# A change to a kernel

A Trainium2 kernel in raw Bass. Each change is traced through the code before it is run; then its result is given, and at the end why.

## The inputs

The reference program's inputs, by name, type and shape:

~~~text
x: float32 [625, 512]
src: int32 [10625]
dst: int32 [10625]
edge_type_3: int32 [10625]
node_type_3: int32 [625]
L0_gnn_W_rel: float32 [3, 512, 512]
L0_gnn_b_rel: float32 [3, 512]
L0_gnn_W_self: float32 [3, 512, 512]
L0_gnn_b_self: float32 [3, 512]
L0_mix_Wqkv: float32 [1536, 512]
L0_mix_temperature: float32 [8, 1, 1]
L0_mix_Wproj: float32 [512, 512]
L0_mix_bproj: float32 [512]
L0_ffn_switch_w: float32 [16, 512]
L0_ffn_switch_b: float32 [16]
L0_ffn_expert_w: float32 [16, 512, 512]
L0_ffn_expert_b: float32 [16, 512]
~~~

## The kernel

This version passes the check below. Parts that the changes do not touch are left out, as marked.

~~~python
import concourse.bass as bass
from concourse import mybir
from contextlib import ExitStack
def gps_layer_kernel(
    nc: bass.Bass,
    x: bass.AP,
    src: bass.AP,
    dst: bass.AP,
    edge_type: bass.AP,
    node_type: bass.AP,
    W_rel: bass.AP,
    b_rel: bass.AP,
    W_self: bass.AP,
    b_self: bass.AP,
    Wqkv: bass.AP,
    temperature: bass.AP,
    Wproj: bass.AP,
    bproj: bass.AP,
    switch_w: bass.AP,
    switch_b: bass.AP,
    expert_w: bass.AP,
    expert_b: bass.AP,
    out: bass.AP,
):
    F32, F16, I32, U32 = mybir.dt.float32, mybir.dt.float16, mybir.dt.int32, mybir.dt.uint32
    ALU = mybir.AluOpType
    ACT = mybir.ActivationFunctionType
    AX = mybir.AxisListType
    P = 128
    N, D = x.shape
    NE = src.shape[0]
    R = W_rel.shape[0]
    NTY = W_self.shape[0]
    H = temperature.shape[0]
    DH = D // H
    EX = switch_w.shape[0]
    CAP = int(1.2 * N / EX)
    NT = (N + P - 1) // P
    TAIL = N - (NT - 1) * P
    NP = NT * P
    KC = D // P
    HP = D // P
    EPS = 1e-5
    WS = 256.0
    RS = 1.0 / WS
    WIN = 32
    NW = NP // WIN
    WT = NW // NT
    J = 5
    GE = J * P
    NG = -(-NE // GE)
    NG += NG % 2
    EPAD = NG * GE
    EC = 85
    EP = NE // EC
    assert EP * EC == NE and EP <= P and NE + GE <= EPAD
    NOKEY = 5000.0
    CS = 48
    HALF = 64
    NBT = EX // 2
    EH = EX // 2
    assert CAP <= CS and EH * CS <= D
    OOB = 100000
    ctx = ExitStack()
    with ctx:
        def sb(name, shape, dt):
            return ctx.enter_context(nc.sbuf_tensor(name, shape, dt))
        def sem(name):
            return ctx.enter_context(nc.semaphore(name))
        NSTAGE, NSPLIT = 3, 4
        x_sb = sb("x_sb", [P, NT, D], F32)
# ... lines 72 to 81 left out
        qnT = early[:, 7680:10240].rearrange("p (g n) -> p g n", g=HP)
# ... lines 83 to 88 left out
        NY = 4
# ... lines 90 to 92 left out
        Pm = xs[:, 0:HP, :]
# ... lines 94 to 98 left out
            .rearrange("p (k e c) -> p k e c", k=KC, e=EX)
        attnT = sb("attnT", [P, HP, P], F32)
        ksumB = xs[:, NT - 1, :]
        k_sum = xs[:, NT - 2, :]
        pre = at_sb[:].rearrange("p t n -> p (t n)").bitcast(F32)
        edges = pre[:, 0:4 * EC].bitcast(I32).rearrange("p (a c) -> p a c", a=4)
        ef = pre[:, 4 * EC:8 * EC].rearrange("p (a c) -> p a c", a=4)
        cmp = pre[:, 8 * EC:10 * EC].rearrange("p (a c) -> p a c", a=2)
        padk = pre[0:1, 10 * EC:10 * EC + EPAD - NE]
        ident = sb("ident", [P, P], F32)
        onesf = sb("onesf", [P, P], F32)
        ones16 = sb("ones16", [P, P], F16)
        tri16 = sb("tri16", [P, P], F16)
        iota_s = sb("iota_s", [P, EX * CS], F16)
        iota_d = sb("iota_d", [P, R, NP], F16)
        iota_e = sb("iota_e", [P, EX], F32)
        sel_rel = sb("sel_rel", [P, R, P], F16)
        sel_row = sb("sel_row", [P, NTY + 1, P], F16)
        brow = sb("brow", [P, D], F32)
        brow_hi = sb("brow_hi", [P, D], F16)
        brow_lo = sb("brow_lo", [P, D], F16)
        temp = sb("temp", [P, HP], F32)
        swb = sb("swb", [P, EX], F32)
        sw_sb = sb("sw_sb", [EX, D], F32)
        swT = sb("swT", [P, KC, EX], F32)
        cnt = sb("cnt", [P, NW], F32)
        lim = sb("lim", [1, NW + 4], F32)
        num = sb("num", [1, NW], F32)
        limi = sb("limi", [1, NW + 1], I32)
        wkeys = sb("wkeys", [P, NW, 2, J], F32)
        gkeys = sb("gkeys", [P, 2, NG, J], F32)
# ... lines 130 to 142 left out
        tbank = [ctx.enter_context(nc.psum_tensor(f"tbank{i}", [P, KC, P], F32)) for i in range(3)]
        mbank = [ctx.enter_context(nc.psum_tensor(f"mbank{i}", [P, D], F32)) for i in range(3)]
        abank = [ctx.enter_context(nc.psum_tensor(f"abank{i}", [P, D], F32)) for i in range(2)]
        key_dram = nc.dram_tensor("key_scratch", (2, EPAD), F32, kind="Internal").ap()
        owner_dram = nc.dram_tensor("owner_scratch", (NBT * P, 2), F32, kind="Internal").ap()
        EXPERTS = [f"e{e}" for e in range(EX)]
        MATS = ["k", "v", "q", "r0", "p", "r1", "r2", "s0", "s1", "s2"] + EXPERTS
        def turns(m):
            return [("turn", m, kc) for kc in range(KC)]
        def directs(m):
            return [("direct", m, h) for h in range(2)]
        def tiles(kind, *rest):
            return [(kind, *rest, t) for t in range(NT)]
        def weave(main, between):
            done, mixed = 0, []
            for i, task in enumerate(main):
                upto = min(len(between), -(-len(between) * (i + 1) // (len(main) - 1)))
                mixed += [task] + between[done:upto]
                done = upto
            return mixed
        def expert(e):
            return [("ex", e, kc) for kc in range(KC)]
        AHEAD = 9
        V = turns("v")
        TASKS = [("norm", 0)] + turns("k") + [("norm", 1), ("norm", 2), ("x", 0), ("norm", 3), ("norm", 4), ("x", 1)]
# ... lines 168 to 181 left out
        AGGPARTS = 5
        BATCHES = [(0, 2), (2, NT)]
# ... lines 184 to 203 left out
        def dispatch(half):
            return [("dp", half, part, kc) for kc in range(KC) for part in range(2)]
# ... lines 206 to 214 left out
            def __init__(self, banks, name):
                self.banks, self.readers, self.first = banks, [], {}
                self.filled, self.act, self.dve = sem(name + "_filled"), sem(name + "_act"), sem(name + "_dve")
            def add(self, task, readers):
                self.first[task] = len(self.readers)
                self.readers.append(readers)
            def bank(self, task):
                return self.banks[self.first[task] % len(self.banks)]
            def count(self, u, reader):
                return sum(reader in r for r in self.readers[:u + 1])
            def wait_filled(self, eng, task):
                eng.wait_ge(self.filled, self.first[task] + 1)
            def wait_act(self, eng, task):
                eng.wait_ge(self.act, self.count(self.first[task], "A"))
            def wait_free(self, eng, task):
                u = self.first[task] - len(self.banks)
                if u >= 0:
                    self.wait_use(eng, u)
            def wait_emptied(self, eng, task):
                self.wait_use(eng, self.first[task])
            def wait_use(self, eng, u):
                if "D" in self.readers[u]:
                    eng.wait_ge(self.dve, self.count(u, "D"))
                else:
                    eng.wait_ge(self.act, self.count(u, "A"))
        tr, mr = Ring(tbank, "turn"), Ring(mbank, "prod")
        MM_READERS = {"k": "A", "q": "A", "v": "D", "r": "AD", "s": "D"}
        for task in TASKS:
# ... lines 243 to 265 left out
        DIRECT = [task for task in TASKS if task[0] == "direct"]
        place = [(whi[i][:], wlo[i][:]) for i in range(NSPLIT)]
        def kdn(ap):
            return ap.rearrange("p (k n) -> p k n", k=KC)
# ... lines 270 to 277 left out
        PLACE = {"k": 0, "v": 1, "q": 2, "r0": 3, "r1": 0, "r2": 1, "s0": 2, "s1": 3, "s2": 0,
# ... lines 279 to 281 left out
        FREED = {4: ("y", NT - 1), 5: ("y", NT - 1), 6: ("self", NT - 1, NTY - 1), 7: ("agg", NT - 1),
                 8: ("agg", NT - 1)}
        def last_use(m):
            if m[0] == "e":
                return ("ex", int(m[1:]))
            return ("self", NT - 1, int(m[1])) if m[0] == "s" else ("mm", m, NT - 1)
        BEFORE = {}
# ... lines 289 to 295 left out
        s_par = sem("params_in")
        s_const = sem("constants")
# ... lines 298 to 302 left out
        s_lnd = sem("even_tile_normalised")
        s_lna = sem("odd_tile_normalised")
# ... lines 305 to 308 left out
        s_blo = sem("bias_lo")
# ... lines 310 to 317 left out
        s_ohf = sem("onehots_free")
# ... lines 319 to 331 left out
        s_init = sem("owners_cleared")
        s_scat = sem("owners_scattered")
        s_own = sem("owners_in")
        s_bt = sem("token_bias_in")
        s_base = sem("base_ready")
        s_add = [sem(f"results_added{i}") for i in range(NY)]
        s_scaled = sem("results_scaled")
        s_out = sem("stored")
        s_pool = sem("pool_step")
        block = ctx.enter_context(nc.Block())
        def rows(t):
            return TAIL if t == NT - 1 else P
        def stage_of(m):
            return stage[MATS.index(m) % NSTAGE]
        def wait_stage(eng, m):
            i = MATS.index(m)
            eng.wait_ge(s_w[i % NSTAGE], 16 * (i // NSTAGE + (i % NSTAGE > 0)))
        def hi_of(m):
            return place[PLACE[m]][0]
        def lo_of(m):
            return place[PLACE[m]][1]
        def wait_split(eng, m):
            if ("turn", m, KC - 1) in tr.first:
                tr.wait_emptied(eng, ("turn", m, KC - 1))
            else:
                eng.wait_ge(s_dlo, DIRECT.index(("direct", m, 1)) + 1)
        def wait_place(eng, m):
            if BEFORE[m] is not None:
                mr.wait_filled(eng, BEFORE[m])
        def slots_in(task):
            return tr.bank(task)[:].rearrange("p k n -> p (k n)")[:, 0:EH * CS]
        def dispatched(task):
            _, half, part, kc = task
            return bT[:, kc, half * EH:(half + 1) * EH, part * HALF:part * HALF + CS]
        @block.sync
        def _(sp):
            for t in range(NT):
                if t == NT - 1:
                    sp.wait_ge(s_const, 2)
                sp.dma_start(x_sb[0:rows(t), t, :], x[t * P:t * P + rows(t), :]).then_inc(s_x[t], 16)
            source = {"k": Wqkv[D:2 * D], "v": Wqkv[2 * D:3 * D], "q": Wqkv[0:D], "p": Wproj}
            for r in range(R):
# ... lines 374 to 378 left out
            for i, m in enumerate(MATS):
# ... lines 380 to 385 left out
                if m == f"e{EX - 2}":
                    for t in range(NT):
                        sp.wait_ge(s_base, t + 1)
                        sp.dma_start(out[t * P:t * P + rows(t), :], x_sb[0:rows(t), t, :]).then_inc(s_out, 16)
                if i == 0:
                    for kc in range(KC):
# ... lines 392 to 400 left out
        def _(pool):
            steps = [0]
            def link(ins):
                steps[0] += 1
                ins.then_inc(s_pool, 1)
                pool.wait_ge(s_pool, steps[0])
            link(nc.gpsimd.memset(ident[:], 0.0))
            nc.gpsimd.affine_select(out=ident[:], in_=ident[:], compare_op=ALU.not_equal, fill=1.0, base=0,
                                    pattern=[[-1, P]], channel_multiplier=1).then_inc(s_const, 1)
            nc.gpsimd.memset(x_sb[:, NT - 1, :], 0.0).then_inc(s_const, 1)
            link(nc.gpsimd.memset(edges[:, 2, :], 2 ** 20))
            flat = "(p c) -> p c"
            pool.dma_start(edges[0:EP, 1, :], dst.rearrange(flat, c=EC)).then_inc(s_edge, 16)
            pool.dma_start(edges[0:EP - 1, 2, :], dst[1:1 + (EP - 1) * EC].rearrange(flat, c=EC)).then_inc(s_edge, 16)
            pool.dma_start(edges[EP - 1:EP, 2, 0:EC - 1], dst[1 + (EP - 1) * EC:NE].unsqueeze(0)).then_inc(s_edge, 16)
            pool.dma_start(edges[0:EP, 0, :], src.rearrange(flat, c=EC)).then_inc(s_edge, 16)
            pool.dma_start(edges[0:EP, 3, :], edge_type.rearrange(flat, c=EC)).then_inc(s_edge, 16)
            link(nc.gpsimd.memset(brow[:], 0.0))
            link(nc.gpsimd.memset(nt_i[:], 0))
            pool.dma_start(brow[0:R, :], b_rel).then_inc(s_par, 16)
            pool.dma_start(brow[R:R + NTY, :], b_self).then_inc(s_par, 16)
            pool.dma_start(brow[R + NTY:R + NTY + 1, :], bproj.unsqueeze(0)).then_inc(s_par, 16)
            pool.dma_start(nt_i[:, 0:NT - 1], node_type[0:(NT - 1) * P].rearrange("(t p) -> p t", p=P),
                           allow_slow_non_contiguous=True).then_inc(s_par, 16)
            pool.dma_start(nt_i[0:TAIL, NT - 1:NT], node_type[(NT - 1) * P:N].unsqueeze(1)).then_inc(s_par, 16)
            tv = temperature.rearrange("(g h) a b -> h (a b g)", h=2)
            for h in range(2):
                pool.dma_start(temp[h * DH:(h + 1) * DH, :], tv[h:h + 1, :].to_broadcast([DH, HP]),
                               allow_slow_non_contiguous=True).then_inc(s_par, 16)
            pool.dma_start(swb[:], switch_b.unsqueeze(0).to_broadcast([P, EX])).then_inc(s_par, 16)
            pool.dma_start(sw_sb[:], switch_w).then_inc(s_par, 16)
            link(nc.gpsimd.memset(sel_rel[:], 0.0))
            link(nc.gpsimd.memset(sel_row[:], 0.0))
            nc.gpsimd.affine_select(out=sel_rel[:], in_=sel_rel[:], compare_op=ALU.not_equal, fill=WS,
                                    base=-(N - (NT - 1) * P), pattern=[[-1000, R], [1, P]], channel_multiplier=1000)
            nc.gpsimd.affine_select(out=sel_row[:, 0:NTY, :], in_=sel_row[:, 0:NTY, :], compare_op=ALU.not_equal,
                                    fill=WS, base=-R, pattern=[[-1, NTY], [0, P]], channel_multiplier=1)
            nc.gpsimd.affine_select(out=sel_row[:, NTY, :], in_=sel_row[:, NTY, :], compare_op=ALU.not_equal,
                                    fill=RS, base=-R - NTY, pattern=[[0, P]], channel_multiplier=1)
            nc.gpsimd.memset(attnT[:], 0.0)
            nc.gpsimd.memset(onesf[:], 1.0).then_inc(s_const, 1)
            nc.gpsimd.iota(iota_s[:], [[1, EX * CS]], base=0, channel_multiplier=0, allow_small_or_imprecise_dtypes=True)
            nc.gpsimd.iota(iota_d[:], [[NP, R], [1, NP]], base=0, channel_multiplier=0,
                           allow_small_or_imprecise_dtypes=True).then_inc(s_const, 1)
            tr.wait_filled(pool, ("x", NT - 1))
            for t in range(1, NT):
                mr.wait_emptied(pool, ("mm", "k", t))
                link(nc.gpsimd.tensor_tensor(k_sum, k_sb[:, 0, :] if t == 1 else k_sum, k_sb[:, t, :], ALU.add))
            pool.sem_inc(s_ksum, 1)
            nc.gpsimd.iota(iota_e[:], [[1, EX]], base=-EX, channel_multiplier=0,
                           allow_small_or_imprecise_dtypes=True)
            link(nc.gpsimd.memset(ones16[:], 1.0))
            nc.gpsimd.affine_select(out=tri16[:], in_=ones16[:], compare_op=ALU.is_gt, fill=0.0, base=0,
                                    pattern=[[1, P]], channel_multiplier=-1).then_inc(s_const, 1)
            link(nc.gpsimd.memset(padk, NOKEY))
            pool.wait_ge(s_ekey, 1)
            pool.dma_start(key_dram[0, 0:NE].rearrange(flat, c=EC), ef[0:EP, 0, :]).then_inc(s_kst, 16)
            pool.dma_start(key_dram[1, 0:NE].rearrange(flat, c=EC), ef[0:EP, 3, :]).then_inc(s_kst, 16)
            for k in range(2):
                pool.dma_start(key_dram[k:k + 1, NE:EPAD], padk).then_inc(s_kst, 16)
            pool.wait_ge(s_kst, 64)
            for k in range(2):
# ... lines 463 to 465 left out
            with pool.Fori(0, NW) as w:
                start = pool.value_load(limi[0:1, bass.ds(w, 1)], min_val=0, max_val=NE)
                pool.dma_start(wkeys[:, bass.ds(w, 1), :, :].rearrange("p w k j -> p (w k) j"),
                               key_dram[:, bass.ds(start, GE)].rearrange("k (p j) -> p k j", j=J))\
                    .then_inc(s_wk, 16)
            nc.gpsimd.memset(nobody[:], OOB).then_inc(s_const, 1)
            nc.gpsimd.iota(token[:, :, 0].bitcast(I32), [[P, NT]], base=0, channel_multiplier=1)\
                .then_inc(s_const, 1)
            pool.wait_ge(s_const, 7)
            pool.dma_start(owner_dram.rearrange("(i p) c -> p i c", p=P), nobody[:].bitcast(F32))\
                .then_inc(s_init, 16)
            pool.wait_ge(s_init, 16)
            pool.wait_ge(s_slot, len(BATCHES))
            for t in range(NT):
                n = rows(t)
                pool.indirect_dma_start(bias_tok[0:n, t, :], None, expert_b,
                                        bass.IndirectOffsetOnAxis(ap=slots[0:n, 1, t:t + 1].bitcast(U32), axis=0),
                                        bounds_check=EX - 1, oob_is_err=False).then_inc(s_bt, 16)
            for t in range(NT):
                n = rows(t)
# ... lines 486 to 491 left out
            for i in range(NBT):
# ... lines 493 to 495 left out
                pool.indirect_dma_start(out, bass.IndirectOffsetOnAxis(
                    ap=owner[0:HALF + CS, i, 0:1].bitcast(U32), axis=0), yexp[0:HALF + CS, i % NY, :], None, bounds_check=N - 1,
                    oob_is_err=False, compute_op=ALU.add).then_inc(s_add[i % NY], 16)
        @block.tensor
        def _(pe):
            def turn(task, chunks):
                tr.wait_free(pe, task)
                for i, chunk in enumerate(chunks):
                    last = nc.tensor.transpose(tr.bank(task)[:, i, :], chunk, ident[:])
                last.then_inc(tr.filled, 1)
            def row_chunks(rows_of):
                return [rows_of[:, kc * P:(kc + 1) * P] for kc in range(KC)]
            def split_product(bank, m, cols, bias):
                first = True
                for kc in range(KC):
                    a, b = xhi[:, kc, cols], xlo[:, kc, cols]
                    for lhs, rhs in ((a, hi_of(m)), (a, lo_of(m)), (b, hi_of(m))):
                        last = nc.tensor.matmul(bank, lhs, rhs[:, kc, :], start=first, stop=False,
                                                skip_group_check=True)
                        first = False
                if bias is not None:
                    for part in (brow_hi, brow_lo):
                        last = nc.tensor.matmul(bank, bias, part[:], start=False, stop=False, skip_group_check=True)
                return last
            def window(bank, b, first):
                for st in range(NT):
                    for j in range(J):
                        last = nc.tensor.matmul(bank[:, st * R * WIN:(st + 1) * R * WIN],
                                                onehot_s[:, b, j, st * P:(st + 1) * P],
                                                onehot_d[:, b, j, :, :].rearrange("p r d -> p (r d)"),
                                                start=(first and st == 0 and j == 0), stop=False,
                                                skip_group_check=True)
                return last
            def self_product(t, r):
                u = mr.first[("self", 0, r)]
                pe.wait_ge(mr.dve, t * NTY + mr.count(u - 3, "D"))
                split_product(mr.bank(("self", 0, r))[:], f"s{r}", bass.ds(t * P, P), sel_row[:, r, :])\
                    .then_inc(mr.filled, 1)
            pe.wait_ge(s_const, 1)
            for task in TASKS:
                kind, i = task[0], task[-1]
                if kind == "turn":
                    m = task[1]
                    if m == MATS[0]:
                        pe.wait_ge(s_first[i], 16)
                    else:
                        wait_stage(pe, m)
                    turn(task, row_chunks(stage_of(m)[:, i, :]))
                elif kind == "x":
                    pe.wait_ge(s_lna if i % 2 else s_lnd, i // 2 + 1)
                    turn(task, row_chunks(xs[:, i, :]))
                elif kind == "mm":
# ... lines 548 to 550 left out
                    if m == "r0" and i == 0:
                        pe.wait_ge(s_blo, 1)
                        pe.wait_ge(s_const, 3)
                    if i == 0:
                        wait_split(pe, m)
                    if m[0] == "r" and i == NT - 1:
                        bias = sel_rel[:, int(m[1]), :]
                    mr.wait_free(pe, task)
                    split_product(mr.bank(task)[:], m, slice(i * P, (i + 1) * P), bias).then_inc(mr.filled, 1)
                elif kind == "kv":
                    mr.wait_free(pe, task)
                    mr.wait_emptied(pe, ("mm", "k", NT - 1))
                    mr.wait_emptied(pe, ("mm", "v", NT - 1))
                    for g in range(HP):
                        c = slice(g * P, (g + 1) * P)
                        for t in range(NT):
                            last = nc.tensor.matmul(mr.bank(task)[:, c], v_sb[:, t, c], k_sb[:, t, c],
                                                    start=(t == 0), stop=(t == NT - 1))
                    last.then_inc(mr.filled, 1)
                elif kind == "ks":
                    pe.wait_ge(s_const, 3)
                    mr.wait_free(pe, task)
                    pe.wait_ge(s_ksum, 1)
# ... lines 574 to 582 left out
                elif kind == "p":
# ... lines 584 to 586 left out
                    mr.wait_free(pe, task)
                    nc.tensor.matmul(mr.bank(task)[:], attnT[:, i, :], projT[:, i, :], start=True,
                                     stop=True).then_inc(mr.filled, 1)
                elif kind == "y":
                    if i == 0:
                        mr.wait_emptied(pe, ("p", HP - 1))
                        tr.wait_emptied(pe, ("qt", NT - 1))
                    mr.wait_free(pe, task)
                    for g in range(HP):
                        nc.tensor.matmul(mr.bank(task)[:], qnT[:, g, i * P:(i + 1) * P], Pm[:, g, :],
                                         start=(g == 0), stop=False, skip_group_check=True)
                    for part in (brow_hi, brow_lo):
                        last = nc.tensor.matmul(mr.bank(task)[:], sel_row[:, NTY, :], part[:],
                                                start=False, stop=False, skip_group_check=True)
                    last.then_inc(mr.filled, 1)
                elif kind == "ab":
                    for r in range(NTY):
                        wait_split(pe, f"s{r}")
                    pe.wait_ge(s_lim, 1)
                    ordered = pe.value_load(limi[0:1, NW:NW + 1], min_val=0, max_val=1)
                    with pe.If(ordered > 0):
                        with pe.Fori(0, NT) as t:
                            for i in range(WT):
                                if i < NTY:
                                    self_product(t, i)
                                pe.wait_ge(s_abf, t * WT + i + 1)
                                pe.wait_ge(s_oh, t * WT + i + 1)
                                window(abank[i % 2], i % 2, True).then_inc(s_ohf, 1)
                    with pe.Else():
                        with pe.Fori(0, NW // 2) as pair:
                            for b in range(2):
                                pe.wait_ge(s_abf, pair * 2 + b + 1)
                                for o in range(2):
                                    pe.wait_ge(s_oh, (pair * 2 + b) * NG + o + 1)
                                    window(abank[b], o, o == 0).then_inc(s_ohf, 1)
                                with pe.Fori(1, NG // 2) as gp:
                                    for o in range(2):
                                        pe.wait_ge(s_oh, (pair * 2 + b) * NG + gp * 2 + o + 1)
                                        window(abank[b], o, False).then_inc(s_ohf, 1)
                        with pe.Fori(0, NT) as t:
                            for r in range(NTY):
                                self_product(t, r)
                elif kind == "sw":
                    tr.wait_free(pe, task)
                    for kc in range(KC):
                        last = nc.tensor.transpose(tr.bank(task)[:, 0, kc * EX:(kc + 1) * EX],
                                                   sw_sb[:, kc * P:(kc + 1) * P], ident[0:EX, 0:EX])
                    last.then_inc(tr.filled, 1)
                elif kind == "agg":
                    u, t, count = task[0:2], task[1], R * NT // AGGPARTS
# ... lines 637 to 646 left out
                    if i == AGGPARTS - 1:
                        last.then_inc(mr.filled, 1)
                elif kind == "lx":
                    pe.wait_ge(s_ln, i + 1)
                    turn(task, row_chunks(xs[:, i, :]))
                elif kind == "lo":
                    tr.wait_emptied(pe, ("lx", i))
                    for kc in range(KC):
                        last = nc.tensor.matmul(abank[0][:, i * EX:(i + 1) * EX], xfT[:, i % 2, kc, :],
                                                swT[:, kc, :], start=(kc == 0), stop=(kc == KC - 1))
                    last.then_inc(s_lgp, 1)
                elif kind == "pos":
                    pe.wait_ge(s_const, 5)
                    pe.wait_ge(s_oh16, i + 1)
                    for t in range(*BATCHES[i]):
                        for o in range(t + 1):
                            last = nc.tensor.matmul(abank[1][:, t * EX:(t + 1) * EX],
                                                    tri16[:] if o == t else ones16[:], oh16[:, o, :],
                                                    start=(o == 0), stop=(o == t))
                    last.then_inc(s_cum, 1)
                elif kind == "dp":
                    _, half, part, kc = task
                    pe.wait_ge(s_xlo if part else s_xhi, NT)
                    pe.wait_ge(s_sel, NT)
                    tr.wait_free(pe, task)
                    for t in range(NT):
                        n = rows(t)
                        last = nc.tensor.matmul(slots_in(task), xf[0:n, part, t, kc * P:(kc + 1) * P],
                                                slot_of[0:n, t, half * EH * CS:(half + 1) * EH * CS],
                                                start=(t == 0), stop=(t == NT - 1))
                    last.then_inc(tr.filled, 1)
                elif kind == "ex":
                    e, u = task[1], ("ex", task[1])
# ... lines 680 to 688 left out
                    if i == KC - 1:
                        last.then_inc(mr.filled, 1)
        @block.scalar
        def _(act):
            act.wait_ge(s_mv, 1)
            nc.scalar.activation(sd[:, 1, :], sd[:, 0, :], ACT.Sqrt).then_inc(s_sd, 1)
            for task in TASKS:
                kind, i = task[0], task[-1]
                if kind in ("turn", "x", "qt", "sw", "lx"):
# ... lines 698 to 718 left out
                    if kind == "lx":
                        act.wait_ge(s_ln, i + 1)
                        nc.scalar.activation(xf[:, 0, i, :], xs[:, i, :], ACT.Copy, scale=WS).then_inc(s_xhi, 1)
                elif kind == "dp" and task[1:3] != (0, 1):
                    if task[1:] == (0, 0, 0):
# ... lines 724 to 731 left out
                        wait_stage(act, m)
                    c = slice(i * KC // 2, (i + 1) * KC // 2)
                    nc.scalar.activation(hi_of(m)[:, c, :], stage_of(m)[:, c, :], ACT.Copy, scale=WS)\
                        .then_inc(s_dhi, 1)
                elif kind == "norm" and i % 2 == 1:
                    act.wait_ge(s_norm, 1)
                    nc.scalar.activation(xs[:, i, :], x_sb[:, i, :], ACT.Identity, bias=sd[:, 2, i:i + 1],
                                         scale=sd[:, 3, i:i + 1]).then_inc(s_lna, 1)
                elif kind == "bias":
                    act.wait_ge(s_par, 9 * 16)
                    nc.scalar.activation(brow_hi[:], brow[:], ACT.Copy, scale=WS).then_inc(s_bhi, 1)
                elif kind == "mm" and task[1][0] in "kqr":
                    m = task[1]
                    mr.wait_filled(act, task)
                    if m[0] == "r":
                        nc.scalar.activation(xr[:, 0, int(m[1]) * NT + i, :], mr.bank(task)[:], ACT.Copy,
                                             scale=RS).then_inc(mr.act, 1)
                    else:
                        nc.scalar.activation((k_sb if m == "k" else q_sb)[:, i, :], mr.bank(task)[:], ACT.Relu,
                                             scale=RS * RS).then_inc(mr.act, 1)
                elif kind == "ks":
                    mr.wait_filled(act, task)
                    nc.scalar.activation(ksumB, mr.bank(task)[:], ACT.Copy).then_inc(mr.act, 1)
                elif kind == "p":
                    mr.wait_filled(act, task)
                    nc.scalar.activation(Pm[:, i, :], mr.bank(task)[:], ACT.Copy).then_inc(mr.act, 1)
                elif kind == "ab":
                    act.sem_inc(s_abf, 2)
                    act.wait_ge(s_kst, 64)
                    counts = at_sb[:].rearrange("p (r s) n -> p s r n", s=NT)
                    def empty_window(w, b):
                        v = abank[b][:, 0:NT * R * WIN].rearrange("p (s r d) -> p s r d", s=NT, r=R)
                        nc.scalar.activation(counts[:, :, :, bass.ds(w * WIN, WIN)], v, ACT.Copy)\
                            .then_inc(s_abf, 1)
                    act.wait_ge(s_lim, 1)
                    ordered = act.value_load(limi[0:1, NW:NW + 1], min_val=0, max_val=1)
                    with act.If(ordered > 0):
                        with act.Fori(0, NT) as t:
                            for i in range(WT):
                                act.wait_ge(s_ohf, t * WT + i + 1 + 2)
                                empty_window(t * WT + i, i % 2)
                    with act.Else():
                        with act.Fori(0, NW // 2) as pair:
                            for b in range(2):
                                act.wait_ge(s_ohf, (pair * 2 + b + 1) * NG + 2)
                                empty_window(pair * 2 + b, b)
                elif kind == "dev":
# ... lines 779 to 784 left out
                elif kind == "ex" and i == KC - 1:
# ... lines 786 to 789 left out
                    nc.scalar.activation(ylow[0:CS, e % 2, :], mr.bank(u)[HALF:HALF + CS, :], ACT.Copy,
                                         scale=RS * RS).then_inc(mr.act, 1)
        @block.vector
        def _(dve):
            steps = [0]
            def link(ins):
                steps[0] += 1
                ins.then_inc(s_step, 1)
                dve.wait_ge(s_step, steps[0])
            V = nc.vector
            def deviation(c, n):
                link(V.reciprocal(sd[:, 2, c:c + n], sd[:, 1, c:c + n]))
                link(V.tensor_tensor(sd[:, 2, c:c + n], sd[:, 2, c:c + n], sd[:, 0, c:c + n], ALU.mult))
                link(V.tensor_tensor(sd[:, 2, c:c + n], sd[:, 2, c:c + n], sd[:, 1, c:c + n], ALU.add))
                link(V.reciprocal(sd[:, 3, c:c + n], sd[:, 2, c:c + n]))
            def turned_low(task, low, high, scale):
                tr.wait_act(dve, task)
                V.scalar_tensor_tensor(out=low, in0=tr.bank(task)[:], scalar=scale, in1=high, op0=ALU.mult,
                                       op1=ALU.subtract).then_inc(tr.dve, 1)
            def kcn(ap):
                return ap.rearrange("p (k n) -> p k n", k=KC)
# ... lines 811 to 837 left out
            def edge_limits():
                link(V.memset(lim[:], 0.0))
                dve.wait_ge(s_cntp, 1)
                link(V.tensor_copy(lim[:, 1:NW], abank[0][0:1, 0:NW - 1]))
                link(V.memset(lim[:, NW:NW + 1], float(NE)))
                link(V.tensor_tensor(num[:], lim[:, 1:NW + 1], lim[:, 0:NW], ALU.subtract))
                link(V.tensor_reduce(lim[:, NW + 1:NW + 2], num[:], AX.X, ALU.max))
                link(V.tensor_scalar(lim[:, NW + 2:NW + 3], lim[:, NW + 1:NW + 2], float(GE), None, ALU.is_le))
                link(V.tensor_scalar(lim[:, NW + 3:NW + 4], abank[0][0:1, NW - 1:NW], 0.0, None, ALU.is_equal))
                link(V.tensor_tensor(lim[:, NW:NW + 1], lim[:, NW + 2:NW + 3], lim[:, NW + 3:NW + 4], ALU.mult))
                V.tensor_copy(limi[:], lim[:, 0:NW + 1]).then_inc(s_lim, 1)
            def onehots(b, w, keys_s, keys_d):
                V.tensor_tensor(onehot_d[:, b], iota_d[:, :, bass.ds(w * WIN, WIN)].unsqueeze(1)
                                .to_broadcast([P, J, R, WIN]),
                                keys_d.unsqueeze(3).to_broadcast([P, J, R, WIN]), ALU.is_equal)
                for j in range(J):
                    last = V.tensor_scalar(onehot_s[:, b, j, 0:N], iota_s[:, 0:N], keys_s[:, :, j], None,
                                           ALU.is_equal)
                last.then_inc(s_oh, 1)
            def self_term(t, r):
                u = mr.first[("self", 0, r)]
                bank, mask = mr.bank(("self", 0, r))[:], nmask[:, r, bass.ds(t, 1)]
                mine = xs[:, bass.ds(t, 1), :].rearrange("p t d -> p (t d)")
                dve.wait_ge(mr.filled, t * NTY + u + 1)
                if r == 0:
                    V.tensor_scalar(mine, bank, mask, None, ALU.mult).then_inc(mr.dve, 1)
                else:
                    dve.wait_ge(mr.dve, t * NTY + mr.count(u, "D") - 1)
                    V.scalar_tensor_tensor(out=mine, in0=bank, scalar=mask, in1=mine, op0=ALU.mult,
                                           op1=ALU.add).then_inc(mr.dve, 1)
            for task in TASKS:
# ... lines 869 to 880 left out
                    c = slice(i * P, (i + 1) * P)
                    turned_low(task, xlo[:, :, c], xhi[:, :, c], 1.0)
                elif kind == "norm" and i % 2 == 0:
                    V.tensor_scalar(xs[:, i, :], x_sb[:, i, :], mv[:, i, 0:1], sd[:, 3, i:i + 1], ALU.subtract,
                                    ALU.mult).then_inc(s_lnd, 1)
                elif kind == "bias":
                    dve.wait_ge(s_bhi, 1)
                    V.scalar_tensor_tensor(out=brow_lo[:], in0=brow[:], scalar=WS, in1=brow_hi[:], op0=ALU.mult,
                                           op1=ALU.subtract).then_inc(s_blo, 1)
                    link(V.tensor_copy(rt[:, 0, :], nt_i[:]))
                    for r in range(NTY):
                        V.tensor_scalar(nmask[:, r, :], rt[:, 0, :], float(r), RS * RS, ALU.is_equal, ALU.mult)\
                            .then_inc(s_step, 1)
                        steps[0] += 1
                    dve.wait_ge(s_step, steps[0])
                elif kind == "edge":
                    edge_keys()
                elif kind == "lim":
                    edge_limits()
                elif kind == "mm" and task[1] == "v":
                    mr.wait_filled(dve, task)
                    V.tensor_scalar(v_sb[:, i, :], mr.bank(task)[:], RS * RS, None, ALU.mult).then_inc(mr.dve, 1)
                elif kind == "mm" and task[1][0] == "r":
                    n = int(task[1][1]) * NT + i
                    mr.wait_act(dve, task)
                    V.scalar_tensor_tensor(out=xr[:, 1, n, :], in0=mr.bank(task)[:], scalar=RS,
                                           in1=xr[:, 0, n, :], op0=ALU.mult, op1=ALU.subtract)\
                        .then_inc(mr.dve, 1)
                elif kind == "kv":
                    dve.wait_ge(s_const, 3)
                    dve.wait_ge(s_par, 9 * 16)
                    mr.wait_filled(dve, task)
                    for h in range(2):
                        c = slice(h * DH, (h + 1) * DH)
                        last = V.tensor_tensor(attnT[c, :, c], kcn(mr.bank(task)[:])[c, :, c],
                                               temp[c, :].unsqueeze(2).to_broadcast([DH, HP, DH]), ALU.mult)
                    last.then_inc(mr.dve, 1)
                elif kind == "den":
                    if i == 0:
                        mr.wait_act(dve, ("ks",))
                        mr.wait_act(dve, ("mm", "q", NT - 1))
                    link(V.tensor_tensor(prod[:, i % 2, :], q_sb[:, i, :], ksumB, ALU.mult))
                    link(V.tensor_reduce(den[:, 0, i, :], prod[:, i % 2, :].rearrange("p (h d) -> p h d", h=H),
                                         AX.X, ALU.add))
                    link(V.tensor_scalar(den[:, 0, i, :], den[:, 0, i, :], 100.0, None, ALU.max))
                    link(V.reciprocal(den[:, 1, i, :], den[:, 0, i, :]))
                    qv = q_sb[:, i, :].rearrange("p (h d) -> p h d", h=H)
                    V.tensor_tensor(qv, qv, den[:, 1, i, :].unsqueeze(2).to_broadcast([P, H, DH]), ALU.mult)\
                        .then_inc(s_qn, 1)
                elif kind == "y":
                    mr.wait_filled(dve, task)
                    V.tensor_tensor(x_sb[:, i, :], mr.bank(task)[:], x_sb[:, i, :], ALU.add).then_inc(mr.dve, 1)
                elif kind == "ab":
                    link(V.memset(onehot_s[:, :, :, N:N + 1], 1.0))
                    V.memset(onehot_s[:, :, :, N + 1:NP], 0.0).then_inc(s_ohf, 2)
                    dve.wait_ge(s_const, 4)
                    dve.wait_ge(s_wk, 16 * NW)
                    dve.wait_ge(s_gk, 32)
                    ordered = dve.value_load(limi[0:1, NW:NW + 1], min_val=0, max_val=1)
                    with dve.If(ordered > 0):
                        with dve.Fori(0, NT) as t:
                            for i in range(WT):
                                dve.wait_ge(s_ohf, t * WT + i + 1)
                                kw = wkeys[:, bass.ds(t * WT + i, 1), :, :]
                                onehots(i % 2, t * WT + i, kw[:, :, 0, :],
# ... lines 946 to 948 left out
                    with dve.Else():
                        with dve.Fori(0, NW) as w:
                            with dve.Fori(0, NG // 2) as gp:
                                for o in range(2):
                                    dve.wait_ge(s_ohf, w * NG + gp * 2 + o + 1)
                                    kg = gkeys[:, :, bass.ds(gp * 2 + o, 1), :]
                                    onehots(o, w, kg[:, 0], kg[:, 1].rearrange("p w j -> p j w"))
# ... lines 956 to 958 left out
                elif kind == "agg" and i == AGGPARTS - 1:
                    u, t = task[0:2], task[1]
                    if t == 0:
                        mr.wait_emptied(dve, ("self", NT - 1, NTY - 1))
                    mr.wait_filled(dve, u)
                    V.scalar_tensor_tensor(out=xs[:, t, :], in0=mr.bank(u)[:], scalar=RS, in1=xs[:, t, :],
# ... lines 965 to 969 left out
                    link(V.bn_aggr(mv[:, t, :], stats[:, t, :]))
                    V.tensor_scalar(sd[:, 0, t:t + 1], mv[:, t, 1:2], EPS, None, ALU.add).then_inc(s_mv, 1)
                elif kind == "dev":
                    dve.wait_ge(s_sd, i + 2)
# ... lines 974 to 1057 left out
_INS = ['x', 'src', 'dst', 'edge_type_3', 'node_type_3', 'L0_gnn_W_rel', 'L0_gnn_b_rel', 'L0_gnn_W_self',
        'L0_gnn_b_self', 'L0_mix_Wqkv', 'L0_mix_temperature', 'L0_mix_Wproj', 'L0_mix_bproj', 'L0_ffn_switch_w',
        'L0_ffn_switch_b', 'L0_ffn_expert_w', 'L0_ffn_expert_b']
def kernel(**inputs):
# ... lines 1062 to 1067 left out
    for name in _INS:
        a = _np.ascontiguousarray(inputs[name])
        arrays[f"in_{name}_dram"] = a
        args.append(nc.dram_tensor(f"in_{name}_dram", a.shape, _mybir.dt.from_np(a.dtype), kind="ExternalInput").ap())
    shape = inputs['x'].shape
    args.append(nc.dram_tensor("out_0_dram", shape, _mybir.dt.float32, kind="ExternalOutput").ap())
# ... lines 1074 to 1077 left out
~~~

## The check

Each version is built for the chip and then run in the instruction-level simulator with its race detector on. The run must end, and the outputs must be finite and agree with the reference within bounds. A version can fail by a data race, a semaphore race, a deadlock, NaN or inf, wrong values, a read of memory that it has not written, or a refusal by the build. The simulator fills memory that was never written with NaN and refuses most reads of bytes that still belong to an earlier tile.

## Change 1, to the kernel above

~~~diff
--- before.py
+++ after.py
@@ -105,6 +105,10 @@
         ef = pre[:, 4 * EC:8 * EC].rearrange("p (a c) -> p a c", a=4)
         cmp = pre[:, 8 * EC:10 * EC].rearrange("p (a c) -> p a c", a=2)
         padk = pre[0:1, 10 * EC:10 * EC + EPAD - NE]
+        o = 10 * EC + EPAD - NE
+        types_i = pre[0:NTY, o:o + NP].bitcast(I32)
+        types_f = pre[0:NTY, o + NP:o + 2 * NP]
+        bproj_all = pre[:, o + 2 * NP:o + 2 * NP + D]
         ident = sb("ident", [P, P], F32)
         onesf = sb("onesf", [P, P], F32)
         ones16 = sb("ones16", [P, P], F16)
@@ -113,10 +117,13 @@
         iota_d = sb("iota_d", [P, R, NP], F16)
         iota_e = sb("iota_e", [P, EX], F32)
         sel_rel = sb("sel_rel", [P, R, P], F16)
-        sel_row = sb("sel_row", [P, NTY + 1, P], F16)
+        sel_type = sb("sel_type", [NTY, P], F16)
         brow = sb("brow", [P, D], F32)
         brow_hi = sb("brow_hi", [P, D], F16)
         brow_lo = sb("brow_lo", [P, D], F16)
+        type_of = brow[0:NTY, 0:NP // 2].bitcast(F16)
+        SELF_ROW = P - 8
+        row_index = sb("row_index", [P, 1], F32)
         temp = sb("temp", [P, HP], F32)
         swb = sb("swb", [P, EX], F32)
         sw_sb = sb("sw_sb", [EX, D], F32)
@@ -338,6 +345,9 @@
         s_scaled = sem("results_scaled")
         s_out = sem("stored")
         s_pool = sem("pool_step")
+        s_bproj = sem("bproj_added")
+        s_types = sem("type_rows_ready")
+        PARAMS = 10
         block = ctx.enter_context(nc.Block())
         def rows(t):
             return TAIL if t == NT - 1 else P
@@ -417,9 +427,11 @@
             pool.dma_start(edges[0:EP, 3, :], edge_type.rearrange(flat, c=EC)).then_inc(s_edge, 16)
             link(nc.gpsimd.memset(brow[:], 0.0))
             link(nc.gpsimd.memset(nt_i[:], 0))
+            link(nc.gpsimd.memset(types_i, -1))
             pool.dma_start(brow[0:R, :], b_rel).then_inc(s_par, 16)
-            pool.dma_start(brow[R:R + NTY, :], b_self).then_inc(s_par, 16)
-            pool.dma_start(brow[R + NTY:R + NTY + 1, :], bproj.unsqueeze(0)).then_inc(s_par, 16)
+            pool.dma_start(brow[SELF_ROW:SELF_ROW + NTY, :], b_self).then_inc(s_par, 16)
+            pool.dma_start(bproj_all, bproj.unsqueeze(0).to_broadcast([P, D])).then_inc(s_par, 16)
+            pool.dma_start(types_i[:, 0:N], node_type.unsqueeze(0).to_broadcast([NTY, N])).then_inc(s_par, 16)
             pool.dma_start(nt_i[:, 0:NT - 1], node_type[0:(NT - 1) * P].rearrange("(t p) -> p t", p=P),
                            allow_slow_non_contiguous=True).then_inc(s_par, 16)
             pool.dma_start(nt_i[0:TAIL, NT - 1:NT], node_type[(NT - 1) * P:N].unsqueeze(1)).then_inc(s_par, 16)
@@ -429,14 +441,18 @@
                                allow_slow_non_contiguous=True).then_inc(s_par, 16)
             pool.dma_start(swb[:], switch_b.unsqueeze(0).to_broadcast([P, EX])).then_inc(s_par, 16)
             pool.dma_start(sw_sb[:], switch_w).then_inc(s_par, 16)
+            assert NP - N > NTY and SELF_ROW > TAIL + R
             link(nc.gpsimd.memset(sel_rel[:], 0.0))
-            link(nc.gpsimd.memset(sel_row[:], 0.0))
-            nc.gpsimd.affine_select(out=sel_rel[:], in_=sel_rel[:], compare_op=ALU.not_equal, fill=WS,
-                                    base=-(N - (NT - 1) * P), pattern=[[-1000, R], [1, P]], channel_multiplier=1000)
-            nc.gpsimd.affine_select(out=sel_row[:, 0:NTY, :], in_=sel_row[:, 0:NTY, :], compare_op=ALU.not_equal,
-                                    fill=WS, base=-R, pattern=[[-1, NTY], [0, P]], channel_multiplier=1)
-            nc.gpsimd.affine_select(out=sel_row[:, NTY, :], in_=sel_row[:, NTY, :], compare_op=ALU.not_equal,
-                                    fill=RS, base=-R - NTY, pattern=[[0, P]], channel_multiplier=1)
+            link(nc.gpsimd.memset(sel_type[:], 0.0))
+            link(nc.gpsimd.affine_select(out=sel_rel[:], in_=sel_rel[:], compare_op=ALU.not_equal, fill=WS,
+                                         base=-TAIL, pattern=[[-1000, R], [1, P]], channel_multiplier=1000))
+            link(nc.gpsimd.affine_select(out=sel_rel[:, 0, :], in_=sel_rel[:, 0, :], compare_op=ALU.not_equal,
+                                         fill=WS, base=SELF_ROW - TAIL - 1, pattern=[[1, P]],
+                                         channel_multiplier=-1))
+            nc.gpsimd.affine_select(out=sel_type[:], in_=sel_type[:], compare_op=ALU.not_equal, fill=1.0,
+                                    base=-TAIL - 1, pattern=[[1, P]], channel_multiplier=-1)
+            nc.gpsimd.iota(row_index[:], [[0, 1]], base=0, channel_multiplier=1,
+                           allow_small_or_imprecise_dtypes=True)
             nc.gpsimd.memset(attnT[:], 0.0)
             nc.gpsimd.memset(onesf[:], 1.0).then_inc(s_const, 1)
             nc.gpsimd.iota(iota_s[:], [[1, EX * CS]], base=0, channel_multiplier=0, allow_small_or_imprecise_dtypes=True)
@@ -447,6 +463,11 @@
                 mr.wait_emptied(pool, ("mm", "k", t))
                 link(nc.gpsimd.tensor_tensor(k_sum, k_sb[:, 0, :] if t == 1 else k_sum, k_sb[:, t, :], ALU.add))
             pool.sem_inc(s_ksum, 1)
+            pool.wait_ge(s_lnd, (NT + 1) // 2)
+            pool.wait_ge(s_lna, NT // 2)
+            pool.wait_ge(s_par, PARAMS * 16)
+            for t in range(NT):
+                nc.gpsimd.tensor_tensor(x_sb[:, t, :], x_sb[:, t, :], bproj_all, ALU.add).then_inc(s_bproj, 1)
             nc.gpsimd.iota(iota_e[:], [[1, EX]], base=-EX, channel_multiplier=0,
                            allow_small_or_imprecise_dtypes=True)
             link(nc.gpsimd.memset(ones16[:], 1.0))
@@ -517,19 +538,23 @@
                     for part in (brow_hi, brow_lo):
                         last = nc.tensor.matmul(bank, bias, part[:], start=False, stop=False, skip_group_check=True)
                 return last
-            def window(bank, b, first):
+            def window(bank, b, w, first):
+                if first:
+                    at = (NT - 1) * R * WIN
+                    nc.tensor.matmul(bank[:, at:at + WIN], sel_type[:], type_of[:, bass.ds(w * WIN, WIN)],
+                                     start=True, stop=False, skip_group_check=True)
                 for st in range(NT):
                     for j in range(J):
                         last = nc.tensor.matmul(bank[:, st * R * WIN:(st + 1) * R * WIN],
                                                 onehot_s[:, b, j, st * P:(st + 1) * P],
                                                 onehot_d[:, b, j, :, :].rearrange("p r d -> p (r d)"),
-                                                start=(first and st == 0 and j == 0), stop=False,
+                                                start=False, stop=False,
                                                 skip_group_check=True)
                 return last
             def self_product(t, r):
                 u = mr.first[("self", 0, r)]
                 pe.wait_ge(mr.dve, t * NTY + mr.count(u - 3, "D"))
-                split_product(mr.bank(("self", 0, r))[:], f"s{r}", bass.ds(t * P, P), sel_row[:, r, :])\
+                split_product(mr.bank(("self", 0, r))[:], f"s{r}", bass.ds(t * P, P), None)\
                     .then_inc(mr.filled, 1)
             pe.wait_ge(s_const, 1)
             for task in TASKS:
@@ -593,15 +618,13 @@
                         tr.wait_emptied(pe, ("qt", NT - 1))
                     mr.wait_free(pe, task)
                     for g in range(HP):
-                        nc.tensor.matmul(mr.bank(task)[:], qnT[:, g, i * P:(i + 1) * P], Pm[:, g, :],
-                                         start=(g == 0), stop=False, skip_group_check=True)
-                    for part in (brow_hi, brow_lo):
-                        last = nc.tensor.matmul(mr.bank(task)[:], sel_row[:, NTY, :], part[:],
-                                                start=False, stop=False, skip_group_check=True)
+                        last = nc.tensor.matmul(mr.bank(task)[:], qnT[:, g, i * P:(i + 1) * P], Pm[:, g, :],
+                                                start=(g == 0), stop=(g == HP - 1))
                     last.then_inc(mr.filled, 1)
                 elif kind == "ab":
                     for r in range(NTY):
                         wait_split(pe, f"s{r}")
+                    pe.wait_ge(s_types, 1)
                     pe.wait_ge(s_lim, 1)
                     ordered = pe.value_load(limi[0:1, NW:NW + 1], min_val=0, max_val=1)
                     with pe.If(ordered > 0):
@@ -611,18 +634,18 @@
                                     self_product(t, i)
                                 pe.wait_ge(s_abf, t * WT + i + 1)
                                 pe.wait_ge(s_oh, t * WT + i + 1)
-                                window(abank[i % 2], i % 2, True).then_inc(s_ohf, 1)
+                                window(abank[i % 2], i % 2, t * WT + i, True).then_inc(s_ohf, 1)
                     with pe.Else():
                         with pe.Fori(0, NW // 2) as pair:
                             for b in range(2):
                                 pe.wait_ge(s_abf, pair * 2 + b + 1)
                                 for o in range(2):
                                     pe.wait_ge(s_oh, (pair * 2 + b) * NG + o + 1)
-                                    window(abank[b], o, o == 0).then_inc(s_ohf, 1)
+                                    window(abank[b], o, pair * 2 + b, o == 0).then_inc(s_ohf, 1)
                                 with pe.Fori(1, NG // 2) as gp:
                                     for o in range(2):
                                         pe.wait_ge(s_oh, (pair * 2 + b) * NG + gp * 2 + o + 1)
-                                        window(abank[b], o, False).then_inc(s_ohf, 1)
+                                        window(abank[b], o, pair * 2 + b, False).then_inc(s_ohf, 1)
                         with pe.Fori(0, NT) as t:
                             for r in range(NTY):
                                 self_product(t, r)
@@ -738,7 +761,7 @@
                     nc.scalar.activation(xs[:, i, :], x_sb[:, i, :], ACT.Identity, bias=sd[:, 2, i:i + 1],
                                          scale=sd[:, 3, i:i + 1]).then_inc(s_lna, 1)
                 elif kind == "bias":
-                    act.wait_ge(s_par, 9 * 16)
+                    act.wait_ge(s_par, PARAMS * 16)
                     nc.scalar.activation(brow_hi[:], brow[:], ACT.Copy, scale=WS).then_inc(s_bhi, 1)
                 elif kind == "mm" and task[1][0] in "kqr":
                     m = task[1]
@@ -887,6 +910,9 @@
                     dve.wait_ge(s_bhi, 1)
                     V.scalar_tensor_tensor(out=brow_lo[:], in0=brow[:], scalar=WS, in1=brow_hi[:], op0=ALU.mult,
                                            op1=ALU.subtract).then_inc(s_blo, 1)
+                    link(V.tensor_copy(types_f, types_i))
+                    dve.wait_ge(s_blo, 1)
+                    V.tensor_scalar(type_of, types_f, row_index[0:NTY, :], None, ALU.is_equal).then_inc(s_types, 1)
                     link(V.tensor_copy(rt[:, 0, :], nt_i[:]))
                     for r in range(NTY):
                         V.tensor_scalar(nmask[:, r, :], rt[:, 0, :], float(r), RS * RS, ALU.is_equal, ALU.mult)\
@@ -908,7 +934,7 @@
                         .then_inc(mr.dve, 1)
                 elif kind == "kv":
                     dve.wait_ge(s_const, 3)
-                    dve.wait_ge(s_par, 9 * 16)
+                    dve.wait_ge(s_par, PARAMS * 16)
                     mr.wait_filled(dve, task)
                     for h in range(2):
                         c = slice(h * DH, (h + 1) * DH)
@@ -928,6 +954,7 @@
                     V.tensor_tensor(qv, qv, den[:, 1, i, :].unsqueeze(2).to_broadcast([P, H, DH]), ALU.mult)\
                         .then_inc(s_qn, 1)
                 elif kind == "y":
+                    dve.wait_ge(s_bproj, i + 1)
                     mr.wait_filled(dve, task)
                     V.tensor_tensor(x_sb[:, i, :], mr.bank(task)[:], x_sb[:, i, :], ALU.add).then_inc(mr.dve, 1)
                 elif kind == "ab":
~~~

### Trace

1. The diff, hunk by hunk.
   - `pre` (a view of `at_sb`) gains `types_i`, `types_f` and `bproj_all`.
   - `sel_row` goes; `sel_type`, `type_of` (over `brow`), `SELF_ROW` and `row_index` come.
   - `s_bproj`, `s_types` and `PARAMS = 10` are new.
   - Pool DMAs: b_self moves to rows 120 on, bproj is broadcast, node types go to `types_i`.
   - Pool selectors: a second select on `sel_rel[:, 0, :]`, `sel_type`, and an iota into `row_index`.
   - Pool adds `bproj_all` to `x_sb`.
   - `window` takes `w` and opens with a type matmul; `self_product` and `y` lose their bias matmuls; PE waits `s_types`.
   - ACT and DVE `s_par` waits use `PARAMS`; DVE builds `type_of`; DVE `y` waits `s_bproj`.

2. Shapes. `early` gives 2560 = 4 * NP, so NP = 640 and NT = 5; D = 512, R = 3, NTY = 3. Taking N = 600 as an example, TAIL = 88. The new assert needs TAIL + 3 < 120, true here.

3. Does `pre` have the room? `at_sb` holds R*NT*NP fp16 = 9600 values, or 4800 fp32 columns. The new end is 850 + (EPAD - NE) + 1280 + 512. With GE = 640 and even NG, EPAD - NE stays under about 1920 at worst, giving 4562. It fits. `type_of` takes 320 fp32 columns of `brow`, under 512. The `sel_row` removal frees more than the new tensors take.

4. Parameter count. The DMAs on `s_par` are b_rel, b_self, bproj, types, nt_i twice, temp twice, swb and sw_sb: 10, total 160. Both printed waits are raised to `PARAMS * 16`. The count matches, and no intermediate value is used.

5. Are the selectors right? `sel_rel` first select: 1000k - 1000r + m - 88 = 0 at k = r, m = 88. The second: 31 + m - k = 0, so k = 31 gives m = 0, k = 120 gives m = 89, k = 122 gives m = 91. Rows 31 to 119 of `brow` are zero from the memset, so they add nothing. `sel_type`: m = 89 + k. The bias rows in xr and the count rows meet at 89..91. Both writes of `sel_rel` are chained by `link`, as the GPSIMD cores require.

6. Does the type matmul survive in the bank? `at` = 4*3*32 = 384, columns 384..415, relation 0 of the last source tile. Its `start=True` writes all 128 rows. The Trainium skill's PSUM page says such a matmul clears the written-bits of the whole bank in the quadrants written. The next matmul, st = 0, writes columns 0..95 with bits clear and overwrites; st = 4 writes 384..479, adding on 384..415 and overwriting the rest. In the fallback only o = 0 passes `first`, so the types are added once. `onehot_s` columns N+1 on are zero, so rows 89..91 hold only types. Values are right, given that the left-out agg lines contract over them.

7. Scale. xr holds WS times the bias in fp16 high plus low; the aggregation multiplies by RS. The old path gave WS*WS and masked by RS*RS. Both yield the bias. Pad tokens have type -1, so `type_of` is 0 there.

8. `x_sb` additions. Pool waits `s_lnd` ≥ 3 and `s_lna` ≥ 2, all five norms, then `s_par`. The norm increments depend on no later Pool work, so no cycle forms. DVE `y` i waits `s_bproj` ≥ i + 1. The final value is x + bproj + y, as before; pad rows received bproj before too.

9. Are `bproj_all` and the types overwritten early? ACT writes counts into `at_sb` only after `s_kst` ≥ 64, whose DMAs Pool issues after linked memsets behind the adds. `types_f` is consumed before `s_types`, on which PE waits before any window, and ACT waits for the window through `s_ohf`. This closes.

10. `type_of` over `brow`. ACT's read ends before `s_bhi`, DVE's before `dve.wait_ge(s_blo, 1)`. The write comes after both. Inputs are fp32 with an fp32 pointer scalar, both from partition 0, legal for the Vector engine. `types_f` is linked. PE reads `sel_type` after `s_const` ≥ 3, which the later Pool memset of `onesf` raises.

11. Who orders `row_index`? It is written by `nc.gpsimd.iota(row_index[:], [[0, 1]], ...)`, with no increment. The first signal behind it is `nc.gpsimd.memset(onesf[:], 1.0).then_inc(s_const, 1)`, raising `s_const` to 3. Its reader is `V.tensor_scalar(type_of, types_f, row_index[0:NTY, :], ...)` in DVE's "bias" branch.

12. Which waits precede that read? `s_bhi` ≥ 1 follows ACT's `s_par` ≥ 160. Those DMAs are issued before `memset(sel_rel)`, hence before the iota, so their completion says nothing of it. `s_blo` is DVE's own. The x loads carry `s_const` ≥ 2 at most, raised far earlier, and PE starts on `s_const` ≥ 1. None reaches 3.

13. Could an earlier DVE task supply it? "kv" waits `dve.wait_ge(s_const, 3)`, and would cover the read if it stood before "bias". The task list is partly left out, and edge_keys too, so this cannot be settled. "bias" must precede r0 on PE (`pe.wait_ge(s_blo, 1)`), and the branches stand norm, bias, edge, lim, mm, kv, which hints that "bias" comes early. Against that, kv repeats the `s_par` wait, which would be redundant after "bias". In the branch itself nothing names the iota.

14. Other accesses. `window`'s register offset `w * WIN` has the form already used in `onehots`. `y` keeps one start and one stop per bank.

15. Weighing. Arithmetic, space, counts and the overlays close. The one opening is `row_index`: written by Pool behind the parameter DMAs and read by DVE on waits that stop at those DMAs. If "bias" runs before "kv", this is an unordered write and read of SBUF, which the race detector should report. A pass depends on an unprinted task position. The forecast leans narrowly towards a data race.

Verdict before the run: it fails with a data race (chance of passing: 45 in 100).

### Result

The version failed with a data race.

~~~text
RaceCondition: Single-core race (core 0)
READ(row_index) without proper synchronization with prior op WRITE(row_index) which is Pool instruction #33, but this READ is only synchronized with Pool instructions through #17.
Prior Instruction I-171 :  PL Iota out=[dt.float32@row_index_set:[[1, 128], [1, 1]]] pattern=[[0, 1]] base=0 channel_multiplier=1 
Current Instruction I-3058 : DVE TensorScalarPtr wait:S[bias_lo]>=1 out=[dt.float16@brow_set:[[1024, 3], [1, 640]]] in=[dt.float32@at_sb_set+2385:[[4800, 3], [1, 640]], dt.float32@row_index_set:[[1, 3], [1, 1]]] op0=AluOpType.is_equal reverse0=False op1=AluOpType.bypass reverse1=False apply_transpose=False is_tensor_scalar_addr=False is_scalar_tensor_tensor=False is_tensor_tensor_scan=False negate_second_output=False  update:S[type_rows_ready]++1
~~~

## Trying a fix

Steps 11 to 13 found it: the write, Pool #33, is the `row_index` iota, while DVE's read (`wait:S[bias_lo]>=1`) is ordered only through Pool #17. The read needs `s_const` ≥ 3, placed directly before it; that count comes from the `onesf` memset behind the iota.

~~~diff
--- before.py
+++ after.py
@@ -913,4 +913,5 @@
                     link(V.tensor_copy(types_f, types_i))
                     dve.wait_ge(s_blo, 1)
+                    dve.wait_ge(s_const, 3)
                     V.tensor_scalar(type_of, types_f, row_index[0:NTY, :], None, ALU.is_equal).then_inc(s_types, 1)
                     link(V.tensor_copy(rt[:, 0, :], nt_i[:]))
~~~

The third `s_const` increment stands behind the iota in Pool order, and "kv" already trusts it for `attnT`. Up to `onesf`, Pool waits only on its own links, so no cycle can form. `sel_rel` and `sel_type` reach PE behind the same count. No count or space changes. The remaining risk is a fault that the race hid, above all in the left-out "agg" lines, which must contract over rows 89 to 91. Chance of passing: 82 in 100.

The patched version passed the check.

The run confirms the added wait in the simulator; a chip was not tried. It cures the fault and keeps the whole change. In the "bias" branch DVE now also waits for the `attnT` and `onesf` memsets behind the iota, which this read does not need. The forecast's "rows 89 to 91" holds only for the trace's example N = 600; the printed form is TAIL + 1 onward.

## Why change 1 failed

The rule is in the Trainium skill's overview page: engines synchronise only through semaphores, so a wait, the reader's own or one that the reader is ordered behind, must count an increment at or behind the producing instruction. Before the change the "bias" branch read no late Pool constant: `nt_i` was set by a linked memset before its DMA, and PE read `sel_row` behind `s_const`. A chip has the same gap: with a late iota the comparison would read whatever bytes `row_index` held before.

The trace in hindsight. The forecast was right. Steps 11 and 12 decided it, and they hold: they named the unsignalled iota, the `s_const` value of 3 that would cover it, and why the `s_par` chain stops short.

Two side remarks are wrong. Step 14 says that `y` "keeps" one stop per bank: before the change every `y` matmul had `stop=False`, and the one stop is new. Step 5 says that the GPSIMD cores require the links between the `sel_rel` writes: those instructions all start at partition 0, so each core meets only its own partitions, and the cross-core rule does not ask for them.

Step 13 rested on left-out task lines. Its counterweight, that kv's repeated `s_par` wait "would be redundant after "bias"", carried no weight: the race shows that no covering wait came first, so "bias" runs ahead of "kv".

The message also bears out the numbers of steps 2 and 3. It prints 640 columns, a row of 4800, and `types_f` at 2385. That makes `EPAD - NE` equal to 895, so `bproj_all` ends at 3537. Step 2's N = 600 stays an example. Step 6 rested on the left-out agg lines; the patched version, which keeps those hunks, supports it in the simulator.

To carry over. When a change adds a value that one engine computes and another reads, find an increment that an engine instruction at or behind the producer makes on completion, and check that the reader waits for it, directly or through an engine that did; a wait on DMAs that the producer's engine issued earlier does not cover it.
